# A change to a kernel

A Trainium2 kernel in raw Bass. Each change is traced through the code before it is run; then its result is given, and at the end why.

## The inputs

From the reference program:

~~~python
kernel_name = 'mk_flamingo_gated_d2_seqx_r4_4bfe82'
~~~

The reference program's inputs, by name, type and shape:

~~~text
x: float32 [4, 1024, 256]
ctx_1024: float32 [4, 77, 256]
mask_BxS2_bf0: bool [4, 77]
g_xattn: float32 [2]
g_ffn: float32 [2]
L0_xattn_Wq_c: float32 [256, 256]
L0_xattn_bq_c: float32 [256]
L0_xattn_Wk_s: float32 [256, 256]
L0_xattn_bk_s: float32 [256]
L0_xattn_Wv_s: float32 [256, 256]
L0_xattn_bv_s: float32 [256]
L0_xattn_Wq_s: float32 [256, 256]
L0_xattn_bq_s: float32 [256]
L0_xattn_Wk_c: float32 [256, 256]
L0_xattn_bk_c: float32 [256]
L0_xattn_Wv_c: float32 [256, 256]
L0_xattn_bv_c: float32 [256]
L0_xattn_Wg: float32 [256, 512]
L0_xattn_bg: float32 [256]
L0_ffn_Wr: float32 [256, 8]
L0_ffn_Wi: float32 [8, 256, 256]
L0_ffn_Wo: float32 [8, 256, 256]
L1_xattn_W: float32 [256, 256]
L1_xattn_b: float32 [256]
L1_ffn_w1_w: float32 [1024, 256]
L1_ffn_w1_s: float32 [1024]
L1_ffn_w2_w: float32 [1024, 256]
L1_ffn_w2_s: float32 [1024]
L1_ffn_h1_w: float32 [1024, 1024]
L1_ffn_h1_s: float32 [1024]
L1_ffn_h2_w: float32 [1024, 1024]
L1_ffn_h2_s: float32 [1024]
L1_ffn_w3_w: float32 [256, 1024]
L1_ffn_w3_s: float32 [256]
~~~

## The kernel

This version passes the check below. Parts that the changes do not touch are left out, as marked.

~~~python
from contextlib import ExitStack
import numpy as np
import concourse.bass as bass
from concourse import mybir
F32 = mybir.dt.float32
F32R = mybir.dt.float32r
BF16 = mybir.dt.bfloat16
I32 = mybir.dt.int32
U8 = mybir.dt.uint8
U16 = mybir.dt.uint16
ALU = mybir.AluOpType
ACT = mybir.ActivationFunctionType
X = mybir.AxisListType.X
P = 128
B, S, D, L = 4, 1024, 256, 77
KC = D // P
JT = S // P
NT = B * JT
G = 4
NG = NT // G
GN = G * P
E = 8
HID = 1024
HC = HID // P
BL = B * L
NW = (2 * KC + 2 * HC) * HID + HC * D
PIECE = 1024
RING = 5
ND = 2
SORTS = [(1, 1), (2, 2)]
NS = len(SORTS)
NJ = [n * JT for b, n in SORTS]
TJ = [(b - 1) * JT for b, n in SORTS]
EB = [2 * n + E - 1 for n in NJ]
JM, EM = max(NJ), max(EB)
CHUNK = 4
NCK = [-(-n // CHUNK) for n in EB]
PAIRS = [-(-n // 2) for n in EB]
# ... lines 39 to 42 left out
assert all(n % 2 == 0 for n in NCK)
XT0 = NT + G * ND
SLICE = PIECE
NCHECK = NW // SLICE
EPS = 1e-5
FAR = -3.0e38
TAKEN = 3.0e38
SCALE = float(D) ** -0.5
COLS = ["bk_s", "bq_s", "bv_s", "bv_c", "bq_c", "bk_c", "b1"]
ROWS = ["bv_s", "bg", "bv_c"]
AW = ["Wk_sT", "Wq_sT", "Wq_c", "Wk_c", "Wv_sT", "WgT0", "Wv_cT", "WgT1", "Wv_c"]
XUPD_A = NT
STATS_A = 2 * B
UP_A = 0
def program(nc, d):
    ctx = ExitStack()
    with ctx:
# ... lines 60 to 71 left out
        def sem(name):
            return ctx.enter_context(nc.semaphore(name))
        x = place("x", "x_residual", [P, NT, D])
        ident = place("small", "identity", [P, P])
        stat = place("small", "ln_stats", [P, JT, 6])
        agg = place("small", "ln_aggregate", [P, JT, 2])
        mv = place("small", "ln_mean_var", [P, NT, 2])
        veps = place("small", "ln_var_eps", [P, NT])
        rstd = place("small", "ln_rstd", [P, NT])
        eps_t = place("small", "eps", [P, JT])
        half_t = place("small", "minus_half", [P, JT])
# ... lines 83 to 104 left out
        KT = place("weights", "keys_T", [P, KC, BL], at=cursor["weights"] - B * 2 * D * 4)
        QT = place("weights", "queries_T", [P, KC, BL])
        VVh = place("weights", "values_and_gate_high", [L, B, 2 * D], F32R,
                    at=cursor["weights"] - 2 * KC * BL * 4 + B * 2 * D * 4)
        IT = place("weights", "interpolation_T", [L, S], F32R)
# ... lines 110 to 126 left out
        SSl = place("weights", "sub2char_and_gate_low", [L, 2, 2 * D], F32R)
        mlp_ring = place("weights", "mlp_pieces", [P, RING, PIECE], F32R, at=wi_at)
        assert NW % PIECE == 0
        w1l = place("weights", "context_weight_low", [P, KC, D], F32R)
# ... lines 131 to 137 left out
        xcT_l = place("weights", "x_norm_c_T_low", [P, KC, GN], F32R, at=cursor["weights"] - KC * GN * 4)
        w1c = place("weights", "context_weight_high_made", [P, KC, D], F32R, at=cursor["weights"] - KC * GN * 4)
        cursor["weights"] += KC * D * 4
        wrb = place("weights", "router_of_batch", [P, KC, E])
# ... lines 142 to 211 left out
        VT = place("work", "values_T", [P, KC, BL])
# ... lines 213 to 277 left out
        PT = place("work", "probs_c_T", [L, GN], at=ud_at)
        EC = place("work", "probs_c", [P, G, L])
        w1t_at = cursor["work"]
        w1t = place("work", "context_weight", [P, KC, D])
        w1h = place("work", "context_weight_high", [P, KC, D], F32R, at=w1t_at)
        ypT = place("work", "context_projected_T", [P, KC, BL])
        mcol = place("work", "mask_bias", [L, B])
        ps = ctx.enter_context(nc.psum_tensor("psum", [P, 8, 512], F32))
# ... lines 286 to 295 left out
        exp_in = sem("expert_weights_loaded")
        ring_in = [sem(f"mlp_piece_loaded_{i}") for i in range(RING)]
        out_done = sem("output_stored")
        gate_ready = sem("gates_ready")
# ... lines 300 to 312 left out
        fw_ps = sem("gate_product_in_psum")
        fw_v = sem("gate_product_saved")
        ex_ps = sem("expert_product_in_psum")
        ex_h = sem("expert_high_saved")
        ex_l = sem("expert_low_saved")
        stats_1 = sem("ln_stats_1_ready")
        inv_1 = sem("ln_rstd_1_ready")
        stats = sem("ln_stats_ready")
        inv = sem("ln_rstd_ready")
        xn_r = sem("x_normalised_ready")
        tp = sem("x_transposed_in_psum")
        xT_r = sem("x_transposed_saved")
        xupd = sem("x_updated")
        s2_ps = sem("scores_back_in_psum")
        s2_b = sem("scores_back_bias_ready")
        p2_r = sem("probs_back_ready")
        s1b_ps = sem("scores_in_psum")
        nm_r = sem("neg_max_ready")
        e1_r = sem("probs_ready")
        ri_r = sem("inv_sum_ready")
        e1n = sem("probs_normalised")
        p2t_ps = sem("probs_back_T_in_psum")
        p2t_v = sem("probs_back_T_saved")
        r2_ps = sem("pooled_in_psum")
        p1t_ps = sem("probs_T_in_psum")
        p1t_v = sem("probs_T_high_saved")
        p1l_v = sem("probs_T_low_saved")
        t2_v = sem("pooled_T_saved")
        so_ps = sem("sub2char_in_psum")
        sf_v = sem("sub2char_saved")
        sh_r = sem("sub2char_high_ready")
        sl_r = sem("sub2char_low_ready")
        fin = sem("both_ways_in_psum")
        th_r = sem("gate_tanh_ready")
        ua_r = sem("update_of_char2sub_ready")
        ub_r = sem("update_of_sub2char_ready")
        up_r = sem("update_ready")
        xh_r = sem("x_T_high_ready")
        rt_ps = sem("router_logits_T_in_psum")
        rt_s = sem("router_logits_T_saved")
        rb_ps = sem("router_logits_in_psum")
        lg_r = sem("router_exponent_ready")
        ee_r = sem("router_exp_ready")
        y_ps = sem("expert_outputs_in_psum")
        y_free = sem("expert_bank_free")
        xp_ps = sem("x_projected_in_psum")
        xp_r = sem("x_projected_saved")
        sc_ps = sem("scores_c_T_in_psum")
        sc_s = sem("scores_c_T_saved")
        sb_ps = sem("scores_c_in_psum")
        mc_r = sem("neg_max_c_ready")
        ec_r = sem("probs_c_ready")
        pt_ps = sem("probs_c_T_in_psum")
        pt_r = sem("probs_c_T_saved")
        o_ps = sem("attended_in_psum")
        yb_r = sem("context_projected_copied")
        tpc = sem("x_transposed_c_in_psum")
        xnc_r = sem("x_normalised_c_ready")
        xTc_r = sem("x_transposed_c_high_saved")
        xTl_r = sem("x_transposed_c_low_saved")
        w1_r = sem("context_weight_halves_ready")
        xupc = sem("x_updated_c")
        stats_c = sem("ln_stats_c_ready")
        inv_c = sem("ln_rstd_c_ready")
        ck_r = sem("weights_slice_examined")
        part_in = [sem(f"piece_to_examine_loaded_{i}") for i in range(3)]
        fill_done = sem("slots_cleared")
        tri_in = sem("rank_constants_loaded")
        xm_r = sem("batch_x_normalised")
        xa_r = sem("batch_x_normalised_once_more")
        rt_b = sem("batch_x_T_in_psum")
        rx_r = sem("batch_x_T_saved")
        rl_b = sem("batch_logits_in_psum")
        lc_r = sem("batch_logits_copied")
        le_r = sem("batch_exponent_ready")
        be_r = sem("batch_exp_ready")
        m_r = sem("chosen_ready")
        rk_ps = sem("rank_in_psum")
        rk_r = sem("rank_copied")
        ix_r = sem("slots_of_batch_ready")
        eid_r = sem("tile_experts_ready")
        sc_done = [sem(f"rows_scattered_{b}") for b in range(NS)]
        xs_in = [sem(f"slot_rows_loaded_{h}") for h in range(2)]
        xt_ps = sem("slot_rows_T_in_psum")
        xsh_r = sem("slot_rows_T_high_ready")
        xsl_r = sem("slot_rows_T_low_ready")
        ye_ps = sem("expert_rows_in_psum")
        ye_r = sem("expert_rows_saved")
        st_done = [sem(f"expert_rows_stored_{h}") for h in range(2)]
        yg_in = sem("expert_rows_gathered")
        cb_r = sem("expert_rows_added")
        fl_v = sem("low_half_sum_ready")
        fl_ps = sem("flag_in_psum")
        fl_r = sem("flag_ready")
        d1_ps = sem("mlp_first_in_psum")
        sil_r = sem("silu_ready")
        h_r = sem("gated_hidden_ready")
        d2_ps = sem("mlp_hidden_in_psum")
        g_r = sem("gelu_ready")
        hi_r = sem("hidden_high_ready")
        lo_r = sem("hidden_low_ready")
        d4_ps = sem("mlp_output_in_psum")
        xd_free = sem("mlp_hidden_first_low_read")
        def col(name, m):
            return cols[:, COLS.index(name), m:m + 1]
        def row(name):
            return rows[:, ROWS.index(name), :]
        def wa(name):
            return aw[:, AW.index(name)]
        def of(t, i, *rest):
            return t[:, bass.ds(i, 1)].rearrange("p o c -> p (o c)")
        class Steps:
            def __init__(self, eng, s):
                self.eng, self.s, self.start, self.n = eng, s, 0, 0
            def mark(self, ins):
                ins.then_inc(self.s, 1)
                self.n += 1
            def wait(self, back=0):
                self.eng.wait_ge(self.s, self.start + self.n - back)
            def link(self, ins):
                self.mark(ins)
                self.wait()
            def enter(self, i, per):
                self.first = self.start + self.n
                self.start, self.n, self.per = self.first + i * per, 0, per
            def leave(self, passes):
                assert self.n == self.per, (self.n, self.per)
                self.start, self.n = self.first + passes * self.per, 0
        def sum_banks(b, j):
            return (2, 3) if b == B - 1 else (j % 2, 2 + j % 2)
        def turn_bank(g, j):
            return 4 + j % 2 if g == 0 else j % 2
        def first_turn(g, j):
            return g == 0 and j < 2
        def route_bank(g):
            return 6 if g == 0 else 0
        def d_bank(c):
            return 2 + 2 * (c % 2)
        def pair_of(i):
            return 2 * (i // E) + i % 2, i % E // 2
        slots = d["slots"]
        yrows = d["yrows"]
        def sort_of_chunk(c):
            return max(i for i in range(NS) if CK0[i] <= c)
        def sort_of(q):
            return max(i for i in range(NS) if Q0[i] <= q)
        def chunk_rows(t, c, n):
            s = sort_of_chunk(c)
            at = (c - CK0[s]) * CHUNK * P
            return t[s][at:at + CHUNK * P, :].rearrange("(p j) c -> p j c", j=CHUNK)[:, 0:n, :]
        def chunk_tiles(c):
            s = sort_of_chunk(c)
            return min(CHUNK, EB[s] - (c - CK0[s]) * CHUNK)
        def pair_tiles(q):
            s = sort_of(q)
            return min(2, EB[s] - (q - Q0[s]) * 2)
        def chunk_of(q):
            s = sort_of(q)
            return CK0[s] + (q - Q0[s]) // 2
        def first_of(q):
            return (q - Q0[sort_of(q)]) % 2 * 2
        def pairs_before(c):
            s = sort_of_chunk(c)
            return Q0[s] + (c - CK0[s]) * 2
        def stores_of(h, s):
            return 16 * (CK0[s] + NCK[s]) // 2
        def ranked_in(n):
            return n if n < NS else None
        def ranked_n(s):
            return s
        def routed_in(n):
            return n // 2 if n % 2 == 0 and n // 2 < NS else None
        def gathers_after(n):
            return n % 2 == 0 and n + 2 < NG
        def added_in(n):
            return n // 2 if n % 2 == 1 and n // 2 < B - 1 else None
        def turn_after(n):
            return 1 if added_in(n) is None else 5
        def turns_at(s, w12, c):
            if s == 0:
                return c - 1 if w12 and 1 <= c <= 4 else None
            return (c - 1 if 1 <= c <= 4 else None) if w12 else (c + 4 if c < 4 else None)
        def logits_at(s, w12, c):
            if s == 0:
                return c - 2 if w12 and 2 <= c <= 5 else None
            return (c - 2 if 2 <= c <= 5 else None) if w12 else (c + 3 if 1 <= c < 5 else None)
        def steps_of(s):
            if s == 0:
                return {"copy": -2, "max": -1, "exp": 0, "mask": 0, "rank": 2, "coef": 1, "slots": 1, "tiles": 3}
            return {"copy": 4, "max": 5, "exp": 6, "mask": 6, "rank": 7, "coef": 6, "slots": 8, "tiles": 11}
        def first_pairs(s):
            return 2 if s == 0 else 0
        def pairs_at(s, c):
            if s == 0:
                return {3: (0, 1), 4: (2, 3, 4), 5: (5, 6), 6: (7, 8, 9), 7: (10, 11)}.get(c, ())
            return {1: (0, 1, 2), 2: (3, 4, 5), 3: (6, 7, 8), 4: (9, 10, 11), 5: (12, 13, 14), 6: (15, 16, 17),
                    7: (18, 19)}.get(c, ())
        def piece_of(stage, c):
            return {"w12": c // 2, "h1": 4 + c, "h2": 12 + c, "w3": 20 + c}[stage]
        def slot_of(n, piece):
            return (NCHECK * n + piece) % RING
        def loads_of(n, piece):
            return 16 * ((NCHECK * n + piece) // RING + 1)
        block = ctx.enter_context(nc.Block())
        @block.sync
        def _(sp):
# ... lines 519 to 521 left out
            def load_x(b):
                sp.dma_start(x[:, b * JT:(b + 1) * JT, :], d["x"][b].rearrange("(p j) c -> p j c", p=P)
                             ).then_inc(x_in[b], 16)
# ... lines 525 to 540 left out
            sp.wait_ge(sl_r, B)
            for i in range(NCHECK - RING):
                if i >= 3:
                    sp.wait_ge(ck_r, i - 2)
                sp.dma_start(part[:, i % 3, :], d["mlp"][RING + i]).then_inc(part_in[i % 3], 16)
            sp.wait_ge(fin, NT)
            sp.wait_ge(th_r, NT)
            sp.wait_ge(xupd, NT)
            def store(n):
                sp.wait_ge(xupd, XUPD_A + G + n * G)
                sp.dma_start(d["out"][n], x[:, n * G:(n + 1) * G, :]).then_inc(out_done, 16)
# ... lines 552 to 569 left out
        N_SMALL = 7 * 16
        N_COLS = 2 * 16
        @block.tensor
        def _(pe):
            mm = pe.matmul
            def transposes(src, slot, done):
                for k in range(KC):
                    last = pe.transpose(ps[:, slot, k * P:(k + 1) * P], src[:, k * P:(k + 1) * P], ident[:])
                last.then_inc(done, 1)
# ... lines 579 to 699 left out
            def a_sum(b, j):
                if j == 0:
                    pe.wait_ge(vh_r, B)
                    pe.wait_ge(vl_r, B)
                    pe.wait_ge(p1t_v, 2 * b + 2)
                    pe.wait_ge(p1l_v, 2 * b + 2)
                    pe.wait_ge(sh_r, b + 1)
                    pe.wait_ge(sl_r, b + 1)
                n = b * JT + j
                if b == B - 1:
                    pe.wait_ge(ua_r, n)
                    pe.wait_ge(ub_r, n)
                elif n >= 2:
                    pe.wait_ge(ua_r, n - 1)
                    pe.wait_ge(ub_r, n - 1)
                t = slice(j * P, (j + 1) * P)
                first, second = sum_banks(b, j)
                mm(ps[:, first, :], P1Th[0:L, t], VVh[0:L, b, :], start=True, stop=False)
                mm(ps[:, first, :], P1Th[0:L, t], VVl[0:L, b, :], start=False, stop=False)
                mm(ps[:, first, :], P1Tl[0:L, t], VVh[0:L, b, :], start=False, stop=False)
                mm(ps[:, first, D:2 * D], IT[0:L, t], SSh[0:L, b % 2, D:2 * D], start=False, stop=False)
                mm(ps[:, first, D:2 * D], IT[0:L, t], SSl[0:L, b % 2, D:2 * D], start=False, stop=True)
                mm(ps[:, second, 0:D], IT[0:L, t], SSh[0:L, b % 2, 0:D], start=True, stop=False)
                mm(ps[:, second, 0:D], IT[0:L, t], SSl[0:L, b % 2, 0:D], start=False, stop=True).then_inc(fin, 1)
            def b_turn(g, s, tiles):
                for j in tiles:
                    pe.wait_ge(xn_r, NT + 1 + j + G * g)
                    if first_turn(g, j):
                        pe.wait_ge(e1_r, NT)
                    else:
                        pe.wait_ge(xT_r, NT - 1 + j + G * g)
                    transposes(xn[:, s * G + j, :], turn_bank(g, j), tp)
            def b_route_T(g, s):
                pe.wait_ge(xT_r, NT + G + G * g)
                if g == 0:
                    pe.wait_ge(t2_v, B)
# ... lines 736 to 791 left out
            pe.wait_ge(map_v, 4)
            project(w1t, 0)
            a_probs_back_T(0)
            gate_product()
# ... lines 796 to 810 left out
            for c in range(1, B):
# ... lines 812 to 838 left out
                if c == B - 1:
                    pe.wait_ge(xT_r, NT + G)
                a_probs_T(c)
            b_route_T(0, 0)
            pe.wait_ge(ua_r, NT - JT)
            pe.wait_ge(ub_r, NT - JT)
            def c_turn(c):
                for pair in range(2):
                    pe.wait_ge(xnc_r, 2 * pair + 2 + G * c)
                    transpose_pair(xnc, pair, tpc)
            def c_project(c):
                pe.wait_ge(xTl_r, 2 * c + 2)
                if c == 0:
                    pe.wait_ge(w1_r, 2)
                for m in range(KC):
                    for k in range(KC):
                        for i, (w, t) in enumerate(((w1h, xcT_h), (w1l, xcT_h), (w1h, xcT_l))):
                            last = mm(ps[:, 2 + m, :], w[:, k, m * P:(m + 1) * P], t[:, k, :],
                                      start=(k == 0 and i == 0), stop=(k == KC - 1 and i == 2))
                    last.then_inc(xp_ps, 1)
# ... lines 859 to 864 left out
            def c_scores(c):
                pe.wait_ge(sc_s, c + 1)
                for j in range(G):
                    last = pe.transpose(ps[:, 3, j * L:(j + 1) * L], scT[:, j * P:(j + 1) * P], ident[0:L, 0:L])
                last.then_inc(sb_ps, 1)
            def c_probs_T(c):
                pe.wait_ge(ec_r, G * c + G)
                for j in range(G):
                    last = pe.transpose(ps[0:L, 2, j * P:(j + 1) * P], EC[:, j, :], ident[:])
                last.then_inc(pt_ps, 1)
            def c_attend(c, b):
                pe.wait_ge(pt_r, c + 1)
                for j in range(G):
                    mm(ps[:, j, 0:D + 1], PT[:, j * P:(j + 1) * P], of(yk, b)[0:L], start=True, stop=True
                       ).then_inc(o_ps, 1)
            def check_weights():
                pe.wait_ge(xupc, 1 + G)
                pe.wait_ge(fl_v, 1)
                mm(ps[0:1, 3, 0:1], lowcol[:], onec[:], start=True, stop=True).then_inc(fl_ps, 1)
# ... lines 884 to 903 left out
            def d_turn(n):
                for pair in range(2):
                    pe.wait_ge(xn_r, XT0 + 2 * pair + 2 + G * n)
                    transpose_pair(xd, pair, tp)
# ... lines 908 to 927 left out
            b_pass(0, 0, None)
            pe.wait_ge(ua_r, NT)
            pe.wait_ge(ub_r, NT)
            b_last_pass(ND - 1, 1)
            def stage_d(short):
                def piece_in(n, piece):
                    t = mlp_ring[:, slot_of(n, piece), :]
                    return t if short else t.bitcast(F32)
# ... lines 936 to 1131 left out
        def _(act):
            for first, end, done in ((0, 1, aw0_in), (1, 2, aw1_in), (2, 4, aw2_in), (4, len(AW), aw3_in)):
                act.dma_start(aw[:, first:end], d["aw"][:, first:end]).then_inc(done, 16)
            act.dma_start(w1t[:], d["w1T"]).then_inc(aw3_in, 16)
            act.dma_start(IT_f[:], d["interp"]).then_inc(it_in, 16)
            act.wait_ge(small_in, N_SMALL)
            act.activation(gt[:], graw[:], ACT.Tanh).then_inc(gate_ready, 1)
            def context_projected():
                for m in range(KC):
                    act.wait_ge(proj, 7 + m)
                    act.activation(ypT[:, m, :], ps[:, m, 0:BL], ACT.Relu, bias=col("b1", m)).then_inc(proj_s, 1)
            def values_high(b):
                act.wait_ge(val_v, 2 * b + 2)
                act.activation(VVh[0:L, b, :], vf[:, b % 2, :], ACT.Copy).then_inc(vh_r, 1)
            def expert(e):
                act.wait_ge(ex_ps, e + 1)
                act.activation(wexp_h[:, :, e * D:(e + 1) * D],
                               ps[:, (e + 2) % 4, :].rearrange("p (m c) -> p m c", m=KC), ACT.Copy).then_inc(ex_h, 1)
            def a_turn(c, tiles):
                for j in tiles:
                    act.wait_ge(tp, c * JT + (j + 1))
                    act.activation(xnT[:, :, j * P:(j + 1) * P],
                                   ps[:, 4 + j % 2, 0:D].rearrange("p (k c) -> p k c", k=KC), ACT.Copy
                                   ).then_inc(xT_r, 1)
            def a_exp_back(c):
                act.wait_ge(s2_b, c + 1)
                for h in range(2):
                    act.activation(P2[:, h * 512:(h + 1) * 512], ps[0:L, 6 + h, :], ACT.Exp, bias=mx2[:, 2:3],
                                   scale=1.0, accum_out=rs2[:, h:h + 1]).then_inc(p2_r, 1)
# ... lines 1161 to 1166 left out
            def a_probs_back_T(c):
                for q in range(2):
                    act.wait_ge(p2t_ps, 2 * c + (q + 1))
                    act.activation(P2T[:, q * G:(q + 1) * G, :],
                                   ps[:, 6 + q, 0:G * L].rearrange("p (j c) -> p j c", j=G), ACT.Copy).then_inc(p2t_v, 1)
            def a_normalise_probs(c, q):
                act.wait_ge(ri_r, 2 * c + (q + 1))
                for j in range(q * G, (q + 1) * G):
                    act.activation(E1[:, j, :], E1[:, j, :], ACT.Copy, scale=ri1[:, j:j + 1]).then_inc(e1n, 1)
            def a_probs_T(c):
                for q in range(2):
                    act.wait_ge(p1t_ps, 2 * c + (q + 1))
                    act.activation(P1Th[0:L, q * GN:(q + 1) * GN], ps[0:L, 4 + q, :], ACT.Copy).then_inc(p1t_v, 1)
            def a_pooled(c):
                act.wait_ge(r2_ps, 2 * c + 2)
                act.activation(t2T[:], ps[:, 6, 0:KC * L].rearrange("p (k c) -> p k c", k=KC), ACT.Copy
                               ).then_inc(t2_v, 1)
            def a_sub2char(c):
                act.wait_ge(sf_v, 2 * c + 2)
                if c >= 2:
                    act.wait_ge(fin, (c - 1) * JT)
                act.activation(SSh[0:L, c % 2, :], SSf[0:L, :], ACT.Copy).then_inc(sh_r, 1)
            def a_sum(b, j):
                n = b * JT + j
                act.wait_ge(fin, n + 1)
                if n >= 2:
                    act.wait_ge(ua_r, n - 1)
                    act.wait_ge(ub_r, n - 1)
                act.activation(th[:, j % 2, :], ps[:, sum_banks(b, j)[0], D:2 * D], ACT.Tanh, scale=0.5).then_inc(th_r, 1)
            def b_high(g, s, tiles):
                for j in tiles:
                    act.wait_ge(tp, NT + 1 + j + G * g)
                    act.activation(xTh[:, s, :, j * P:(j + 1) * P],
                                   ps[:, turn_bank(g, j), 0:D].rearrange("p (k c) -> p k c", k=KC), ACT.Copy
                                   ).then_inc(xh_r, 1)
            def b_logits(g):
                act.wait_ge(rt_ps, g + 1)
                act.activation(lgT[:], ps[0:E, route_bank(g), :], ACT.Copy).then_inc(rt_s, 1)
            def b_exp(g):
                act.wait_ge(lg_r, g + 1)
                act.activation(pex[:], lsub[:], ACT.Exp).then_inc(ee_r, 1)
# ... lines 1208 to 1218 left out
            a_pooled(0)
            for e in range(1, 5):
                expert(e)
            a_normalise_probs(0, 0)
            a_normalise_probs(0, 1)
            act.wait_ge(it_in, 16)
            act.activation(IT[:], IT_f[:], ACT.Copy).then_inc(it_r, 1)
            for e in range(5, E):
                expert(e)
                if e < E - 1:
                    a_turn(1, (2 * e - 10, 2 * e - 9))
            a_turn(1, (4, 5))
            a_turn(1, (6, 7))
            a_sub2char(0)
            a_probs_T(0)
            for c in range(1, B):
                a_exp_back(c)
                a_exp(c, (0, 1))
                a_sum(c - 1, 0)
                a_exp(c, (2, 3))
                a_sum(c - 1, 1)
                a_exp(c, (4, 5))
                a_probs_back_T(c)
                a_sum(c - 1, 2)
                a_exp(c, (6, 7))
                a_sum(c - 1, 3)
                a_pooled(c)
                a_normalise_probs(c, 0)
                a_sum(c - 1, 4)
                if c < B - 1:
                    a_turn(c + 1, (0, 1))
                else:
                    b_high(0, 0, (0, 1))
                a_sub2char(c)
                if c < B - 1:
                    a_turn(c + 1, (2, 3))
                a_sum(c - 1, 5)
                if c < B - 1:
                    a_turn(c + 1, (4, 5))
                else:
                    b_high(0, 0, (2, 3))
                a_normalise_probs(c, 1)
                a_sum(c - 1, 6)
                if c < B - 1:
                    a_turn(c + 1, (6, 7))
                a_sum(c - 1, 7)
                a_probs_T(c)
            b_logits(0)
            b_exp(0)
            def examine(slices):
                for i in slices:
                    if i < NCHECK - RING:
                        act.wait_ge(part_in[i % 3], 16 * (i // 3 + 1))
                        words = part[:, i % 3, :]
                    else:
                        words = mlp_ring[:, i - (NCHECK - RING), :]
                        act.wait_ge(ring_in[i - (NCHECK - RING)], 16)
                    low = words.bitcast(U16).rearrange("p (n h) -> p n h", h=2)[:, :, 0:1]
                    act.activation(dump[:], low.rearrange("p n o -> p (n o)"), ACT.Copy,
                                   accum_out=lowsum[:, i:i + 1]).then_inc(ck_r, 1)
                    act.wait_ge(ck_r, i + 1)
            def c_turn(c):
                for pair in range(2):
                    act.wait_ge(tpc, 1 + pair + 2 * c)
                    act.activation(xcT_h[:, :, 2 * pair * P:(2 * pair + 2) * P],
                                   ps[:, pair, :].rearrange("p (k c) -> p k c", k=KC), ACT.Copy).then_inc(xTc_r, 1)
            def c_project(c):
                for m in range(KC):
                    act.wait_ge(xp_ps, 2 * c + m + 1)
                    act.activation(xpT[:, m, :], ps[:, 2 + m, :], ACT.Relu, bias=col("b1", m)).then_inc(xp_r, 1)
            def c_scores_T(c, b):
                act.wait_ge(sc_ps, c + 1)
                act.wait_ge(yb_r, b + 1)
                act.activation(scT[:], ps[0:L, 2, :], ACT.Identity, bias=mcolb[:, 0:1]).then_inc(sc_s, 1)
            def c_exp(c):
                act.wait_ge(mc_r, c + 1)
                for j in range(G):
                    act.activation(EC[:, j, :], ps[:, 3, j * L:(j + 1) * L], ACT.Exp, bias=nmc[:, j:j + 1],
                                   scale=1.0).then_inc(ec_r, 1)
            def c_probs_T(c):
                act.wait_ge(pt_ps, c + 1)
                act.activation(PT[:], ps[0:L, 2, :], ACT.Copy).then_inc(pt_r, 1)
            a_sum(B - 1, 0)
            examine(range(0, 1))
            a_sum(B - 1, 1)
            examine(range(1, 3))
            a_sum(B - 1, 2)
            b_high(1, 1, (0, 1))
            examine(range(3, 4))
            a_sum(B - 1, 3)
            b_high(1, 1, (2, 3))
            examine(range(4, 6))
            a_sum(B - 1, 4)
            examine(range(6, 7))
            b_logits(1)
            examine(range(7, 8))
            a_sum(B - 1, 5)
            examine(range(8, 10))
            a_sum(B - 1, 6)
            examine(range(10, 11))
            b_exp(1)
            a_sum(B - 1, 7)
            examine(range(11, 14))
            c_turn(0)
            examine(range(14, 16))
            c_project(0)
            examine(range(16, 18))
            c_scores_T(0, 0)
            examine(range(18, 19))
            c_exp(0)
            examine(range(19, 20))
            c_probs_T(0)
            examine(range(20, NCHECK))
            act.wait_ge(fl_ps, 1)
            act.activation(flag[:], ps[0:1, 3, 0:1], ACT.Copy).then_inc(fl_r, 1)
            def stage_d(short):
                def turn(n):
                    for pair in range(2):
                        act.wait_ge(tp, XT0 + 1 + pair + 2 * n)
                        dst, done = (xdT_h, xh_r) if short else (xdT_f, xT_r)
                        act.activation(dst[:, :, 2 * pair * P:(2 * pair + 2) * P],
                                       ps[:, pair, :].rearrange("p (k c) -> p k c", k=KC), ACT.Copy
                                       ).then_inc(done, 1)
                def r_turn(s, p):
                    bank = 6 + p % 2 if p < 4 else 4 + p % 2
                    act.wait_ge(rt_b, R0[s] + p + 1)
                    if p >= 2:
                        act.wait_ge(rl_b, R0[s] + p - 1)
                    elif s:
                        act.wait_ge(ye_ps, Q0[s])
                    act.activation(xmT[:, p % 2], ps[:, bank, :].rearrange("p (k c) -> p k c", k=KC), ACT.Copy
                                   ).then_inc(rx_r, 1)
                def r_exp(s):
                    act.wait_ge(le_r, s + 1)
                    act.activation(rpex[:, 0:NJ[s], :], rlsub[:, 0:NJ[s], :], ACT.Exp).then_inc(be_r, 1)
                def s_high(q):
                    n = pair_tiles(q) * P
                    act.wait_ge(xt_ps, q + 1)
                    if q >= 2:
                        act.wait_ge(ye_ps, q - 1)
                    act.activation(xsh[:, q % 2, :, 0:n],
                                   ps[:, 4 + q % 2, :].rearrange("p (k c) -> p k c", k=KC)[:, :, 0:n],
                                   ACT.Copy).then_inc(xsh_r, 1)
                def s_save(q):
                    c, n = chunk_of(q), pair_tiles(q)
                    first, s = first_of(q), sort_of(q)
                    act.wait_ge(ye_ps, q + 1)
                    if q == Q0[s] and q:
                        act.wait_ge(cb_r, TJ[s])
                    if c >= 2 and first == 0:
                        act.wait_ge(st_done[c % 2], 16 * (c // 2))
                    act.activation(ys[:, c % 2, first:first + n, :].rearrange("p j c -> p (j c)"),
                                   ps[:, 2 + q % 2, 0:n * D], ACT.Copy).then_inc(ye_r, 1)
                    if first:
                        act.wait_ge(ye_r, q + 1)
                        act.dma_start(chunk_rows(yrows, c, CHUNK), ys[:, c % 2]).then_inc(st_done[c % 2], 16)
                def high(c, full, part, ready, count):
                    if short:
                        act.wait_ge(ready, count)
                        act.activation(part[:, c, :], full[:, c, :], ACT.Copy).then_inc(hi_r, 1)
                def group(n, b):
                    r, s, at = ranked_in(n), routed_in(n), turn_after(n)
                    for c in range(HC):
                        act.wait_ge(d1_ps, HC * n + c + 1)
                        act.activation(ha_f[:, c, :], ps[:, d_bank(c), :], ACT.Silu,
                                       scale=sc1[:, 0, c:c + 1]).then_inc(sil_r, 1)
# ... lines 1385 to 1435 left out
        def _(dve):
            st = Steps(dve, dstep)
            def wait_alone(s, value):
                if not isinstance(value, int):
                    dve.compute_val(value)
                dve.wait_ge(const_ready, 4)
                dve.wait_ge(s, value)
            def steps_alone():
                wait_alone(st.s, st.start + st.n)
            def measure(tile, k):
                st.mark(dve.bn_stats(stat[:, k, :], of(x, tile)))
# ... lines 1447 to 1452 left out
            def normalise(tile, dst, done=xn_r):
                dve.tensor_scalar(dst, of(x, tile), mv[:, bass.ds(tile, 1), 0:1].rearrange("p o c -> p (o c)"),
                                  rstd[:, bass.ds(tile, 1)], ALU.subtract, ALU.mult).then_inc(done, 1)
# ... lines 1456 to 1513 left out
            def values_low(b):
                dve.wait_ge(vh_r, b + 1)
                dve.tensor_tensor(VVl[0:L, b, :], vf[:, b % 2, :], VVh[0:L, b, :].bitcast(F32), ALU.subtract
                                  ).then_inc(vl_r, 1)
            def gate_product():
                dve.wait_ge(fw_ps, 1)
                dve.tensor_copy(wa("Wv_c"), ps[:, 0, :].rearrange("p (k c) -> p k c", k=KC)).then_inc(fw_v, 1)
                dve.tensor_copy(bvg[:], ps[0:L, 1, 0:D]).then_inc(fw_v, 1)
# ... lines 1522 to 1548 left out
            def a_inverse(c, q):
                dve.wait_ge(e1_r, c * JT + (q + 1) * G)
                dve.reciprocal(ri1[:, q * G:(q + 1) * G], rs1[:, q * G:(q + 1) * G]).then_inc(ri_r, 1)
# ... lines 1552 to 1565 left out
            def a_sub2char_low(c):
                dve.wait_ge(sh_r, c + 1)
                dve.tensor_tensor(SSl[0:L, c % 2, :], SSf[0:L, :], SSh[0:L, c % 2, :].bitcast(F32), ALU.subtract
                                  ).then_inc(sl_r, 1)
            def a_sum(b, j):
                q, n = j % 2, b * JT + j
                first, second = sum_banks(b, j)
                dve.wait_ge(th_r, n + 1)
                if n >= 2:
                    wait_alone(xupd, n - 1)
                dve.scalar_tensor_tensor(ua[:, q, :], th[:, q, :], 1.0, ps[:, first, 0:D], ALU.add, ALU.mult
                                         ).then_inc(ua_r, 1)
                dve.scalar_tensor_tensor(ub[:, q, :], th[:, q, :], 1.0, ps[:, second, 0:D], ALU.subtract, ALU.mult
                                         ).then_inc(ub_r, 1)
            def a_measure(b, tiles):
                for i in tiles:
                    wait_alone(xupd, b * JT + i + 1)
                    measure(b * JT + i, G + i % G)
                    if i % G == G - 1:
                        aggregate(b * JT + i + 1 - G, G, G, stats)
            def b_norm(g, s, tiles):
                dve.wait_ge(tp, NT - G + G * g)
                for j in tiles:
                    normalise(G * g + j, xn[:, s * G + j, :])
# ... lines 1590 to 1681 left out
                    a_start(c + 1, range(4))
                else:
                    dve.wait_ge(r2_ps, 2 * B)
                    b_norm(0, 0, range(G))
                a_sum(c - 1, 4)
                a_sub2char(c)
                if c < B - 1:
                    a_start(c + 1, range(4, JT))
                else:
                    b_low(0, 0, (0, 1))
                a_measure(c - 1, (2,))
                a_sub2char_low(c)
                a_sum(c - 1, 5)
                a_measure(c - 1, (3,))
                a_sum(c - 1, 6)
                if c == B - 1:
                    b_low(0, 0, (2, 3))
                a_measure(c - 1, (4,))
                a_sum(c - 1, 7)
                if c < B - 1:
                    a_measure(c - 1, (5,))
                a_probs_T(c)
            dve.wait_ge(y_free, 4)
            b_route(0, 0)
            def b_add(g, s, m):
                for h in range(2):
                    for i in (2 * m, 2 * m + 1):
                        j, pair = pair_of(i)
                        e = 2 * pair + h
                        if h == 0:
                            dve.wait_ge(y_ps, 4 * G * g + i + 1)
                            dve.wait_ge(y_free, 4 * G * g + i + 3)
                        else:
                            st.wait(back=1 - i % 2)
                        ins = dve.scalar_tensor_tensor(of(x, G * g + j), ps[:, 4 + i % 4, h * D:(h + 1) * D],
                                                       coef[:, s, j, e:e + 1], of(x, G * g + j), ALU.mult, ALU.add)
                        if h == 0:
                            st.mark(ins)
                        else:
                            ins.then_inc(y_free, 1)
            def b_measure(g, half):
                wait_alone(y_free, 4 * G * g + 4 + (half + 1) * E)
                for j in (2 * half, 2 * half + 1):
                    measure(G * g + j, j)
            def b_end(g):
                b_measure(g, 1)
                aggregate(G * g, G, 0, stats)
            def c_batch(b):
                st.link(dve.tensor_copy(mcolb[:], mcol[:, bass.ds(b, 1)]))
                dve.tensor_copy(yTb[:], ypT[:, :, bass.ds(b * L, L)]).then_inc(yb_r, 1)
            def c_norm(c):
                dve.wait_ge(inv, INV_A + 1 + c if c else INV_A)
                for j in range(G):
                    normalise(G * c + j, xnc[:, j, :], xnc_r)
            def c_low(c):
                for pair in range(2):
                    dve.wait_ge(xTc_r, 2 * c + pair + 1)
                    t = slice(2 * pair * P, (2 * pair + 2) * P)
                    dve.tensor_tensor(xcT_l[:, :, t], ps[:, pair, :].rearrange("p (k c) -> p k c", k=KC),
                                      xcT_h[:, :, t].bitcast(F32), ALU.subtract).then_inc(xTl_r, 1)
            def halve_context_weight():
                st.link(dve.tensor_copy(w1c[:], w1t[:]))
                dve.tensor_tensor(w1l[:], w1t[:], w1c[:].bitcast(F32), ALU.subtract).then_inc(w1_r, 1)
                dve.wait_ge(w1_r, 1)
                dve.tensor_copy(w1h[:], w1c[:].bitcast(F32)).then_inc(w1_r, 1)
                dve.wait_ge(w1_r, 2)
            def c_max(c):
                dve.wait_ge(sb_ps, c + 1)
                dve.tensor_reduce(nmc[:], ps[:, 3, 0:G * L].rearrange("p (j c) -> p j c", j=G), X, ALU.max,
                                  negate=True).then_inc(mc_r, 1)
            def c_update(c):
                dve.wait_ge(o_ps, G * c + G)
                st.link(dve.reciprocal(ric[:], ps[:, 0:G, D:D + 1].rearrange("p j o -> p (j o)")))
                for j in range(G):
                    t = G * c + j
                    dve.scalar_tensor_tensor(of(x, t), ps[:, j, 0:D], ric[:, j:j + 1], of(x, t),
                                             ALU.mult, ALU.add).then_inc(xupc, 1)
            def c_stats(c):
                for j in range(G):
                    wait_alone(xupc, 2 + G * c + j)
                    measure(G * c + j, G + j)
                aggregate(G * c, G, G, stats_c)
            def norm(n):
                for j in range(G):
                    normalise(G * n + j, xd[:, j, :])
            def check_weights():
                dve.wait_ge(ck_r, NCHECK)
                dve.tensor_reduce(lowcol[:], lowsum[:], X, ALU.add).then_inc(fl_v, 1)
            def b_pass(g, s, first=False):
                for m in range(G * E // 4):
                    if first:
                        a_sum(B - 1, m)
                        if m >= 2:
                            a_measure(B - 1, (m - 2,))
                    elif m == 0:
                        b_end(g - 1)
                    if m < 2:
                        b_norm(g + 1, 1 - s, (2 * m, 2 * m + 1))
                    b_add(g, s, m)
                    if m == 1 and first:
                        a_measure(B - 2, (5, 6, 7))
                    if m == 2:
                        b_low(g + 1, 1 - s, (0, 1))
                    if m == 3:
                        b_low(g + 1, 1 - s, (2, 3))
                        b_measure(g, 0)
                    if m == 6:
                        b_route(g + 1, 1 - s)
            def b_last_pass(g, s):
                b_end(g - 1)
                c_batch(0)
                for m in range(G * E // 4 - 2):
                    b_add(g, s, m)
                    if m == 0:
                        c_norm(0)
                        halve_context_weight()
                        c_low(0)
                    if m == 1:
                        a_measure(B - 1, (6, 7))
                    if m == 2:
                        dve.wait_ge(fin, NT)
                        st.mark(dve.memset(rlg[:], FAR))
                        st.mark(dve.memset(rwant[:], FAR))
                        for t in (Mz, M2, M4, M8, Mc, t1, t2, t4, t8):
                            st.mark(dve.memset(t[:], 0.0))
                        c_max(0)
                    if m == 3:
                        b_measure(g, 0)
                    if m == 4:
                        check_weights()
                        c_update(0)
                        c_stats(0)
                dve.wait_ge(inv_c, 1)
                norm(0)
            b_pass(0, 0, True)
            b_last_pass(ND - 1, 1)
            def r_norm(s, p):
                if p == 0:
                    dve.wait_ge(inv, 4 if s == 0 else INV_A + 1)
                    if s:
                        dve.wait_ge(xt_ps, Q0[s])
                if p >= JT // 2:
                    dve.wait_ge(rt_b, R0[s] + p - JT // 2 + 1)
                for i in range(2):
                    j = 2 * p + i
                    normalise(JT + TJ[s] + j, xm[:, j % JT, :], xm_r)
            def r_norm_again(s, tiles):
                if tiles[0] == 0:
                    dve.wait_ge(sc_done[s], 16 * 2 * JT)
                for j in tiles:
                    normalise(JT + TJ[s] + j, xm[:, j, :], xa_r)
            def r_copy(s):
                n = NJ[s]
                dve.wait_ge(rl_b, R0[s] + n // 2)
                dve.tensor_copy(rlg[:, 0:n, 0:E], ps[:, 0, 0:n * E].rearrange("p (j e) -> p j e", j=n)
                                ).then_inc(lc_r, 1)
            def r_max(s):
                n = NJ[s]
                dve.wait_ge(lc_r, s + 1)
                for j in range(n):
                    st.mark(dve.max(rtop[:, j, :], rlg[:, j, 0:E]))
                st.wait()
                dve.tensor_tensor(rlsub[:, 0:n], rlg[:, 0:n, 0:E], rtop[:, 0:n, 0:1].broadcast_to([P, n, E]),
                                  ALU.subtract).then_inc(le_r, 1)
                st.link(dve.tensor_copy(rwant[:, 0:n, 0:2], rtop[:, 0:n, 0:2]))
                for j in range(n):
                    st.mark(dve.match_replace(rmarked[:, j, :], rwant[:, j, :], rlg[:, j, :], TAKEN))
            def r_mask(s):
                n = NJ[s]
                st.wait()
                st.link(dve.tensor_scalar(Mz[:, 4:4 + n, :], rmarked[:, 0:n, 0:E], TAKEN, None, ALU.is_ge))
                st.link(dve.tensor_tensor(M2[:, 4:4 + n, :], Mz[:, 4:4 + n, :], Mz[:, 3:3 + n, :], ALU.add))
                st.link(dve.tensor_tensor(M4[:, 4:4 + n, :], M2[:, 4:4 + n, :], M2[:, 2:2 + n, :], ALU.add))
                if n == JT:
                    dve.tensor_tensor(Mc[:, 1:1 + n, :], M4[:, 4:4 + n, :], M4[:, 0:n, :], ALU.add).then_inc(m_r, 1)
                else:
                    st.link(dve.tensor_tensor(M8[:, 8:8 + n, :], M4[:, 4:4 + n, :], M4[:, 0:n, :], ALU.add))
# ... lines 1859 to 1949 left out
                def update(n, j):
                    dve.wait_ge(d4_ps, G * n + j + 1)
                    dve.wait_ge(xupd, XUPD_A - 1 + j + G * n)
                    dve.tensor_tensor(ud[:, j % 2, :], ps[:, 2 + j, 0:D], sc3[:], ALU.mult).then_inc(up_r, 1)
# ... lines 1954 to 2033 left out
                    update(n, 2)
                    update(n, 3)
                b_add(ND - 1, 1, G * E // 4 - 2)
                low_turn(0)
                b_add(ND - 1, 1, G * E // 4 - 1)
                b_end(ND - 1)
                group(0, 0, False)
                for n in range(1, NG - 1):
                    group(n, (n + 1) // 2, n % 2 == 1)
                group(NG - 1, None, False)
            steps_before = st.start + st.n
            dve.wait_ge(fl_r, 1)
            long = dve.value_load(flag[:].bitcast(I32))
            with dve.If(long == 0):
                stage_d(True)
            st.start, st.n = steps_before, 0
            with dve.Else():
                stage_d(False)
        @block.gpsimd
        def _(pool):
            st = Steps(pool, pstep)
            def invert(t0, n, n_stats, ready=stats, done=inv):
                pool.wait_ge(ready, n_stats)
                v = mv[:, bass.ds(t0, n), 1:2].rearrange("p t o -> p (t o)")
                st.link(pool.tensor_tensor(veps[:, bass.ds(t0, n)], v, eps_t[:, 0:n], ALU.add))
                pool.tensor_tensor(rstd[:, bass.ds(t0, n)], veps[:, bass.ds(t0, n)], half_t[:, 0:n], ALU.pow
                                   ).then_inc(done, 1)
            pool.wait_ge(const_ready, 4)
            invert(0, JT, 2, stats_1, inv_1)
            invert(JT, JT, 4, stats_1, inv_1)
            pool.wait_ge(inv_1, 2)
            for b in range(B):
                if b + 2 < B:
                    invert((b + 2) * JT, JT, 2 * b + 6, stats_1, inv_1)
                for j in range(JT):
                    xt = of(x, b * JT + j)
                    pool.wait_ge(ua_r, b * JT + (j + 1))
                    st.link(pool.tensor_tensor(xt, xt, ua[:, j % 2, :], ALU.add))
                    pool.wait_ge(ub_r, b * JT + (j + 1))
                    pool.tensor_tensor(xt, xt, ub[:, j % 2, :], ALU.subtract).then_inc(xupd, 1)
                    if j == 2 and b == B - 1:
                        invert((b - 1) * JT + G, G, 2 * b)
                    if j == JT - 2:
                        invert(b * JT, G, 2 * b + 1)
                if b < B - 2:
                    invert(b * JT + G, G, 2 * b + 2)
            def piece_free(r):
                n, piece = r // NCHECK, r % NCHECK
                if piece < 4:
                    pool.wait_ge(d1_ps, HC * n + 2 * piece + 2)
                elif piece < 20:
                    pool.wait_ge(d2_ps, 2 * HC * n + piece - 3)
                else:
                    pool.wait_ge(d4_ps, G * n + G)
            def load_piece(r):
                if r >= RING:
                    piece_free(r - RING)
                pool.dma_start(mlp_ring[:, r % RING, :], d["mlp"][r % NCHECK]).then_inc(ring_in[r % RING], 16)
            pool.wait_ge(fin, NT)
            pool.wait_ge(th_r, NT)
            pool.wait_ge(xupd, NT)
            for r in range(RING):
                load_piece(r)
            invert(0, G, STATS_A)
            invert((B - 1) * JT + G, G, STATS_A + 1)
            invert(0, G, 1, stats_c, inv_c)
            invert(G, G, STATS_A + 2)
            def scatter(s, tiles):
                for j in tiles:
                    for i in range(2):
                        pool.indirect_dma_start(
                            slots[s], bass.IndirectOffsetOnAxis(ap=slot[:, TJ[s] + j, i:i + 1], axis=0),
                            xm[:, j % JT, :], None).then_inc(sc_done[s], 16)
            def gather(g):
                for j in range(G):
                    for i in range(2):
                        pool.indirect_dma_start(
                            yg[:, i, j, :], None, yrows[min(g // 2 - 1, NS - 1)],
                            bass.IndirectOffsetOnAxis(ap=slot[:, G * g + j - JT, i:i + 1], axis=0)).then_inc(yg_in, 16)
            def add(n):
                for j in range(G):
                    pool.wait_ge(up_r, UP_A + 1 + G * n + j)
                    xt = of(x, G * n + j)
                    pool.tensor_tensor(xt, xt, ud[:, j % 2, :], ALU.add).then_inc(xupd, 1)
            for n in range(NG):
                r, s, a = ranked_in(n), routed_in(n), added_in(n)
                for piece in range(NCHECK):
                    if piece == (15 if a is None else 18) and n + 1 < NG:
                        invert(G * n + G, G, n + 2, stats_c, inv_c)
                    if piece == 20:
                        add(n)
                    if r == 0 and 6 <= piece < 10:
                        if piece == 6:
                            pool.wait_ge(ix_r, 1)
                            pool.wait_ge(fill_done, 16 * NS)
                        scatter(0, (2 * piece - 12, 2 * piece - 11))
                    if r == 1 and 15 <= piece < 19:
                        if piece == 15:
                            pool.wait_ge(ix_r, 2)
                        scatter(1, (JT + 2 * piece - 30, JT + 2 * piece - 29))
                    if n == 2 and 2 <= piece < 6:
                        pool.wait_ge(xa_r, 2 * piece - 2)
                        scatter(1, (2 * piece - 4, 2 * piece - 3))
                    if a is not None and piece == 7:
                        invert(G * (n + 1), G, STATS_A + n + 2)
                    if a is not None and piece == 8:
                        pool.wait_ge(cb_r, JT * a + G)
                        gather(n + 2)
                    if a is not None and piece == 16:
                        invert(G * (n + 2), G, STATS_A + n + 3)
                    p = NCHECK * n + piece + RING
                    if p < NCHECK * NG:
                        load_piece(p)
                if gathers_after(n):
                    if s is not None:
                        for h in range(2):
                            pool.wait_ge(st_done[h], stores_of(h, s))
                    else:
                        pool.wait_ge(cb_r, G * n)
                    gather(n + 2)
INV_A = 2 * B
def interpolation():
    pos = (np.arange(S, dtype=np.float32) + np.float32(0.5)) * np.float32(L / S) - np.float32(0.5)
    pos = np.clip(pos, np.float32(0), np.float32(L - 1))
    lo = np.floor(pos).astype(np.int32)
    hi = np.minimum(lo + 1, L - 1)
# ... lines 2160 to 2164 left out
def kernel(**inputs):
# ... lines 2166 to 2168 left out
    def chunks(w):
        return np.ascontiguousarray(w.reshape(-1, P, w.shape[-1]).transpose(1, 0, 2))
    def column(v):
        return np.ascontiguousarray(v.reshape(-1, P).T)
# ... lines 2173 to 2210 left out
    d = {n: nc.dram_tensor("in_" + n, v.shape, mybir.dt.from_np(v.dtype), kind="ExternalInput").ap()
         for n, v in arrays.items()}
    d["out"] = nc.dram_tensor("out", (NG, P, G, D), F32, kind="ExternalOutput").ap()
    for n in ("slots", "yrows"):
        d[n] = [nc.dram_tensor(f"{n}_{b}", (NCK[b] * CHUNK * P, D), F32, kind="Internal").ap() for b in range(NS)]
# ... lines 2216 to 2220 left out
~~~

## The check

Each version is built for the chip and then run in the instruction-level simulator with its race detector on. The run must end, and the outputs must be finite and agree with the reference within bounds. A version can fail by a data race, a semaphore race, a deadlock, NaN or inf, wrong values, a read of memory that it has not written, or a refusal by the build. The simulator fills memory that was never written with NaN and refuses most reads of bytes that still belong to an earlier tile.

## Change 1, to the kernel above

~~~diff
--- before.py
+++ after.py
@@ -371,6 +371,7 @@
         xTc_r = sem("x_transposed_c_high_saved")
         xTl_r = sem("x_transposed_c_low_saved")
         w1_r = sem("context_weight_halves_ready")
+        w1c_r = sem("context_weight_rounded")
         xupc = sem("x_updated_c")
         stats_c = sem("ln_stats_c_ready")
         inv_c = sem("ln_rstd_c_ready")
@@ -1277,6 +1278,12 @@
                     act.activation(dump[:], low.rearrange("p n o -> p (n o)"), ACT.Copy,
                                    accum_out=lowsum[:, i:i + 1]).then_inc(ck_r, 1)
                     act.wait_ge(ck_r, i + 1)
+            def round_context_weight():
+                act.wait_ge(fin, NT)
+                act.activation(w1c[:], w1t[:], ACT.Copy).then_inc(w1c_r, 1)
+            def round_context_weight_in_place():
+                act.wait_ge(w1_r, 1)
+                act.activation(w1h[:], w1c[:].bitcast(F32), ACT.Copy).then_inc(w1_r, 1)
             def c_turn(c):
                 for pair in range(2):
                     act.wait_ge(tpc, 1 + pair + 2 * c)
@@ -1318,8 +1325,10 @@
             examine(range(10, 11))
             b_exp(1)
             a_sum(B - 1, 7)
+            round_context_weight()
             examine(range(11, 14))
             c_turn(0)
+            round_context_weight_in_place()
             examine(range(14, 16))
             c_project(0)
             examine(range(16, 18))
@@ -1740,11 +1749,8 @@
                     dve.tensor_tensor(xcT_l[:, :, t], ps[:, pair, :].rearrange("p (k c) -> p k c", k=KC),
                                       xcT_h[:, :, t].bitcast(F32), ALU.subtract).then_inc(xTl_r, 1)
             def halve_context_weight():
-                st.link(dve.tensor_copy(w1c[:], w1t[:]))
+                dve.wait_ge(w1c_r, 1)
                 dve.tensor_tensor(w1l[:], w1t[:], w1c[:].bitcast(F32), ALU.subtract).then_inc(w1_r, 1)
-                dve.wait_ge(w1_r, 1)
-                dve.tensor_copy(w1h[:], w1c[:].bitcast(F32)).then_inc(w1_r, 1)
-                dve.wait_ge(w1_r, 2)
             def c_max(c):
                 dve.wait_ge(sb_ps, c + 1)
                 dve.tensor_reduce(nmc[:], ps[:, 3, 0:G * L].rearrange("p (j c) -> p j c", j=G), X, ALU.max,
@@ -2092,9 +2098,11 @@
             pool.wait_ge(fin, NT)
             pool.wait_ge(th_r, NT)
             pool.wait_ge(xupd, NT)
-            for r in range(RING):
+            for r in range(3):
                 load_piece(r)
             invert(0, G, STATS_A)
+            for r in range(3, RING):
+                load_piece(r)
             invert((B - 1) * JT + G, G, STATS_A + 1)
             invert(0, G, 1, stats_c, inv_c)
             invert(G, G, STATS_A + 2)
~~~

### Trace

**Step 1. The hunks, in order.**
- Semaphore list: `w1c_r` is new.
- ACT definitions: `round_context_weight` waits `fin` at NT, reads `w1t`, writes `w1c`, increments `w1c_r`. `round_context_weight_in_place` waits `w1_r >= 1`, reads `w1c`, writes `w1h`, increments `w1_r`.
- ACT sequence: the first call goes after `a_sum(B - 1, 7)`, the second after `c_turn(0)` and before `examine(range(14, 16))`.
- DVE `halve_context_weight`: the copy into `w1c` becomes a wait on `w1c_r`. The copy into `w1h` goes, and with it the waits `w1_r >= 1` and `w1_r >= 2`.
- Pool: `invert(0, G, STATS_A)` moves between the loads of ring pieces 2 and 3.

**Step 2. `w1c_r` and the first ACT instruction.** NT = 4*8 = 32. `act.wait_ge(fin, NT)` needs all 32 PE sums, and `a_sum(B - 1, 7)` on ACT already waits for `fin` at n + 1 = 32. Could it hang? The 32nd `fin` comes from PE, which needs `ua_r` and `ub_r` for the preceding sums. DVE produces those in `b_pass(0, 0, True)`, before `b_last_pass`, where the new wait on `w1c_r` stands. No cycle. `w1c_r` has one incrementer and one target of 1.

**Step 3. Operands.** `w1t` is F32 in SBUF and `w1c` is F32R in SBUF, [P, 2, 256] each. ACT may read and write SBUF, and a Copy activation does the rounding that the DVE copy did. Writers of `w1t`: the DMA that increments `aw3_in`; PE runs `project(w1t, 0)` long before and ACT consumes `proj` in `context_projected`. The PE wait on `aw3_in` is in a left-out part. Legal operands.

**Step 4. Where does `w1c` lie?** `xcT_l` is placed `at=cursor["weights"] - KC * GN * 4`, and so is `w1c` on the next line, followed by `cursor["weights"] += KC * D * 4`. The body of `place` is left out, so the question is whether a placement with `at` moves the cursor to `at` plus size. The line for `VVh` tests it: `KT` at c - 8192, size 2*308*4 = 2464; `QT` next, 2464 more. With a moving cursor it stands at c - 8192 + 4928, and `at = cursor - 4928 + 8192` gives c exactly. For `xcT_l`, size 2*512*4 = 4096: start c' - 4096, cursor back at c'. `w1c` then starts at c' - 4096 again, size 2*256*4 = 2048, and the added 2048 restores c'. If `at` did not move the cursor, both expressions would still evaluate to the same address. Either way `w1c` and `xcT_l` start at one byte. Per partition `w1c` covers bytes 0 to 2047, exactly `xcT_l[:, 0, 0:512]`.

**Step 5. What held that pair apart before?** The DVE program in `b_last_pass`, m == 0, is `c_norm(0)`, `halve_context_weight()`, `c_low(0)`. In the old text DVE itself read `w1c` for `w1h`, then `dve.wait_ge(w1_r, 2)` held until that read had completed; only then did `c_low(0)` write `xcT_l`. The removed block takes this wait along.

**Step 6. The new order, by hand.** DVE: `wait_ge(w1c_r, 1)`; tensor_tensor writes `w1l`, reads `w1c`, increments `w1_r` to 1. Next DVE enters `c_low(0)`, pair 0: `dve.wait_ge(xTc_r, 2 * c + pair + 1)`, value 1. Then it writes `xcT_l[:, :, 0:256]`, whose k = 0 part is bytes 0 to 1023, the whole of `w1c[:, 0, :]`. Pair 1 waits for `xTc_r >= 2` and writes columns 256 to 511, k = 0 at bytes 1024 to 2047, the whole of `w1c[:, 1, :]`.
ACT: `c_turn(0)` pair 0 increments `xTc_r` to 1, pair 1 to 2. After both comes `act.wait_ge(w1_r, 1)` and the Copy that reads all of `w1c` into `w1h`.

**Step 7. Does any wait order the ACT read before the DVE writes?** The values of `xTc_r` that DVE waits for are produced by ACT instructions in front of the reading Copy, so they do not cover it. The ACT increment of `w1_r` to 2 is waited for by PE in `c_project` (`pe.wait_ge(w1_r, 2)`), not by DVE. `xTl_r` runs from DVE to PE. The other direction is not ordered either: the ACT Copy waits for `w1_r >= 1`, which precedes both `c_low` writes. The Trainium skill's architecture page says that engines run in parallel with their own instruction streams and synchronise only through semaphores, and that unsynchronised concurrent access to the same memory is a real hazard. None stands here: a write on DVE and a read on ACT of the same SBUF bytes, unordered.

**Step 8. Could the DVE `w1l` read itself clash with these writes?** It reads `w1c` and is followed on the same engine by `c_low` writes to `xcT_l`. Whether this write behind a read on one queue matters need not be settled for the forecast. The ACT read suffices.

**Step 9. `w1h` against `w1t`.** They share `w1t_at`. The ACT write of `w1h` waits for `w1_r >= 1`, the completion of DVE's read of `w1t`; ACT's own earlier read of `w1t` completed before `w1c_r`, which DVE awaited. PE reads `w1h` and `w1l` after `w1_r >= 2`. The order of the two increments is fixed by the ACT wait. Clean.

**Step 10. Earlier tenants of the `w1c` bytes.** ACT now writes them right after `fin = 32`, before DVE reaches `halve_context_weight`. Which buffers lie under c' - 4096 depends on lines left out, so nothing is concluded there.

**Step 11. Pool.** `invert(0, G, STATS_A)` waits for `stats >= 8`. Batch 3 tiles 0 to 3 give the seventh and `b_end(0)` the eighth; DVE does both without ring pieces 3 and 4. NCHECK = 22528/1024 = 22, so `examine` meets ring slots from i = 17, slots 3 and 4 at i = 20 and 21, in the last call, after ACT's `c_probs_T(0)`. `b_end(0)` is far before it. No cycle; the later loads only arrive later.

**Step 12. Deadlock among ACT and DVE.** `c_turn(0)` on ACT needs `tpc`, PE needs `xnc_r`, DVE gives it in `c_norm(0)` ahead of the new wait; the ACT wait `w1_r >= 1` needs only DVE's tensor_tensor. Everything advances.

**Step 13. Weighing.** The program should run to its end in respect of progress, but the ACT read of `w1c` and the DVE writes of `xcT_l` on the same 2048 bytes per partition are unordered on every schedule. If the write lands first, `w1h` also holds wrong values, yet the race would be reported first. The forecast is a data race.

Verdict before the run: it fails with a data race (chance of passing: 4 in 100).

### Result

The version read memory that it had not written, or went out of bounds.

~~~text
RuntimeError: Attempt to read data for sbuf tensor context_weight_high_made_110 (id: 67) accessed memory that's potentially conflicting with
  - x_norm_c_T_low_109 (line 71, 
~~~

## Trying a fix

Steps 5 to 7 found this fault. The message's `context_weight_high_made_110` (id 67) is `w1c`, read by the relocated ACT Copy; `x_norm_c_T_low_109`, listed with line 71, is `xcT_l`, already written by `c_low(0)`. The text after line 71 is cut. DVE needs the dropped `w1_r >= 2` wait.

~~~diff
--- before.py
+++ after.py
@@ -1752,4 +1752,5 @@
                 dve.wait_ge(w1c_r, 1)
                 dve.tensor_tensor(w1l[:], w1t[:], w1c[:].bitcast(F32), ALU.subtract).then_inc(w1_r, 1)
+                dve.wait_ge(w1_r, 2)
             def c_max(c):
                 dve.wait_ge(sb_ps, c + 1)
~~~

The second `w1_r` increment is the completion of the ACT read, so both `c_low(0)` writes now follow it. No cycle arises: ACT needs `c_turn(0)`, fed by the earlier `c_norm(0)`, and `w1_r >= 1`, and `c_low(0)` already depended on that turn. The increments are ordered by the ACT wait. The remaining risk is an earlier tenant of the `w1c` bytes, which the earlier ACT write might meet; the wait on `fin` likely covers it. Chance of passing: 88 in 100.

The patched version passed the check.

The pass confirms that the returned wait on `w1_r` is enough in the simulator; the patched version was not run on a chip. The patch cures the fault. In exchange, the first write of `c_low(0)`, which needed only `xTc_r` at 1, now also waits for ACT's second turn Copy and for the Copy into `w1h`. That the wait on `fin` covers earlier tenants was a guess at left-out lines; the Pool hunk was not tested alone. Issuing the Copy before `c_turn(0)` is another place.

## Why change 1 failed

The rule is in the check: most reads of bytes that belong to another tile are refused. Before the change, DVE's own `dve.wait_ge(w1_r, 2)` protected the pair.

In the failing version DVE needs only `xTc_r` at 1 for its first write, while ACT still has the second pair to turn before it reads `w1c`. The message shows that a write to `xcT_l` did come before that read. A chip could be harmed: `w1h` could receive pieces of `xcT_l` (not run).

The trace in hindsight. Steps 4 to 7 reached the real cause: the shared bytes, the removed wait and the two unordered accesses. Step 13 turned it into the wrong kind of failure with "yet the race would be reported first", which no step had tested.

Step 6 held the numbers for the test. DVE writes after `xTc_r` reaches 1, and ACT must finish a further 512-column Copy before it reads `w1c`. The write was thus likely to come first, and the check as printed refuses most reads of bytes held by another tile.

The counts in steps 2, 6 and 11 recount correctly.

To carry over. When a read of an overlaid buffer moves to another engine and its completion wait goes with the old code, find the next writer under the other name and the wait that holds it. Then walk the likely order, since a write that lands first can be met as a refused read under the old name instead of as a race.
